# A change to a kernel

A Trainium2 kernel in raw Bass. Each change is traced through the code before it is run; then its result is given, and at the end why.

## The inputs

The reference program's inputs, by name, type and shape:

~~~text
L0_attn_x: float32 [4, 1024, 128]
L0_attn_Wq: float32 [128, 128]
L0_attn_bq: float32 [128]
L0_attn_Wk: float32 [128, 128]
L0_attn_bk: float32 [128]
L0_attn_Wv: float32 [128, 128]
L0_attn_bv: float32 [128]
L0_attn_Wo: float32 [128, 128]
L0_attn_bo: float32 [128]
L0_ffn_centroids: float32 [8, 128]
L0_ffn_ln_g: float32 [8, 128]
L0_ffn_ln_b: float32 [8, 128]
L0_ffn_W1: float32 [8, 128, 512]
L0_ffn_b1: float32 [8, 512]
L0_ffn_W2: float32 [8, 512, 128]
L0_ffn_b2: float32 [8, 128]
L1_attn_Wq: float32 [128, 1024]
L1_attn_Wk: float32 [128, 1024]
L1_attn_Wv: float32 [128, 1024]
L1_attn_Wproj: float32 [1024, 128]
L1_attn_q_rms_w: float32 [64]
L1_attn_k_rms_w: float32 [64]
L1_attn_omega: float32 [16]
L1_attn_u: float32 [16, 64]
L1_ffn_w1_w: float32 [512, 128]
L1_ffn_w1_s: float32 [512]
L1_ffn_w2_w: float32 [512, 128]
L1_ffn_w2_s: float32 [512]
L1_ffn_h1_w: float32 [512, 512]
L1_ffn_h1_s: float32 [512]
L1_ffn_h2_w: float32 [512, 512]
L1_ffn_h2_s: float32 [512]
L1_ffn_w3_w: float32 [128, 512]
L1_ffn_w3_s: float32 [128]
~~~

## The kernel

This version passes the check below. Parts that the changes do not touch are left out, as marked.

~~~python
from contextlib import ExitStack
from itertools import chain
import numpy as np
import concourse.bass as bass
from concourse import mybir
from concourse.alu_op_type import AluOpType as ALU
ACT = mybir.ActivationFunctionType
AX = mybir.AxisListType
F32 = mybir.dt.float32
F32R = mybir.dt.float32r
BF16 = mybir.dt.bfloat16
P = 128
BANK = 512
CHUNK = 512
TILES = CHUNK // P
EPS = 1e-5
POS = 64
# ... lines 18 to 20 left out
class Lane:
    def __init__(self, nc, engine, name, per):
        self.sem, self.engine, self.per, self.base, self.n = nc.alloc_semaphore(name), engine, per, per, 0
        if per:
            engine.sem_inc(self.sem, per)
    def begin(self, it):
        self.base, self.n = it * self.per + self.per, 0
    def did(self, instruction, k=1):
        instruction.then_inc(self.sem, k)
        self.n += k
        return self.n
    def need(self, engine, number):
        if not (isinstance(self.base, int) and self.base + number == 0):
            engine.wait_ge(self.sem, self.base + number)
def settle(*lanes):
    found, said = [x.n for x in lanes], [x.per for x in lanes]
    assert found == said, (found, said)
def interleave(main, side, n_main, n_side):
    given, left = 0.0, 0
    for n, _ in enumerate(main):
        given += n_side / n_main
        while left < given and next(side, "end") != "end":
            left += 1
        if left < given:
            left = given
    for _ in side:
        pass
def barrier(nc):
    nc.all_engine_barrier()
def sbuf(nc, ctx, name, shape, dt=F32):
    return ctx.enter_context(nc.sbuf_tensor(name, shape, dt))
def attention(nc, ps, const, tag, qh, ql, kh, kl, extra, v_of, y_of, groups, heads, seq):
    NB = 4
# ... lines 54 to 62 left out
    RING = 3
# ... lines 64 to 67 left out
    with ExitStack() as ctx:
        QA = [sbuf(nc, ctx, f"{tag}QA{b}", [P, heads, W], F32R) for b in range(NB)]
        KA = [sbuf(nc, ctx, f"{tag}KA{b}", [P, heads, W], F32R) for b in range(NB)]
        QB = [sbuf(nc, ctx, f"{tag}QB{b}", [P, heads, W], F32R) for b in range(NB)] if two else None
        KB = [sbuf(nc, ctx, f"{tag}KB{b}", [P, heads, W], F32R) for b in range(NB)] if two else None
        V = [sbuf(nc, ctx, f"{tag}V{b}", [P, IT, P]) for b in range(NB)]
# ... lines 74 to 77 left out
        spare = sbuf(nc, ctx, f"{tag}spare", [P, RING])
# ... lines 79 to 88 left out
        O = ps[:, 6, :]
        D = ps[:, 7, :]
        ld = [nc.alloc_semaphore(f"{tag}_loaded{b}") for b in range(NB)]
        s1_full = nc.alloc_semaphore(f"{tag}_s1_full")
        s1_free = nc.alloc_semaphore(f"{tag}_s1_free")
        mx_done = nc.alloc_semaphore(f"{tag}_mx_done")
        t_full = nc.alloc_semaphore(f"{tag}_t_full")
        neg_full = nc.alloc_semaphore(f"{tag}_neg_full")
        row_full = [nc.alloc_semaphore(f"{tag}_row_full{b}") for b in range(NB)]
        s2_full = nc.alloc_semaphore(f"{tag}_s2_full")
        p_full = nc.alloc_semaphore(f"{tag}_p_full")
        p_free = nc.alloc_semaphore(f"{tag}_p_free")
        s2_masked = nc.alloc_semaphore(f"{tag}_s2_masked")
        summed = nc.alloc_semaphore(f"{tag}_summed")
        d_copied = nc.alloc_semaphore(f"{tag}_d_copied")
        d_turned = nc.alloc_semaphore(f"{tag}_d_turned")
        r_full = nc.alloc_semaphore(f"{tag}_r_full")
        rb_full = nc.alloc_semaphore(f"{tag}_rb_full")
# ... lines 107 to 113 stand in the diff
        nc.vector.sem_inc(o_done, 1)
        DA = HC if two else 0
        if two:
            nc.gpsimd.sem_inc(summed, R)
            nc.tensor.sem_inc(d_turned, HC)
        for c in range(HC):
            nc.vector.sem_inc(stored[c], 16)
        def load(g, b, first=True, second=True):
            parts = []
            if first:
                parts += [(QA, r, s) for r, s in qh] + [(KA, r, s) for r, s in kh]
                if two:
                    parts += [(QB, r, s) for r, s in ql] + [(KB, r, s) for r, s in kl]
            if second:
                parts += [(KA if k else QA, r, s) for k, r, s in extra]
            for buf, (r0, r1), src in parts:
                nc.sync.dma_start(buf[b][r0:r1, :, :].bitcast(F32), src(g)).then_inc(ld[b], 16)
            if first:
                nc.sync.dma_start(V[b][:, :, :], v_of(g)).then_inc(ld[b], 16)
# ... lines 133 to 161 left out
            nc.tensor.transpose(S1[0][0:heads * IT, 0:P], mx[:, b % 2, :, :].rearrange("p h t -> p (h t)"), const["ident"][:, :]).then_inc(t_full, 1)
# ... lines 163 to 253 left out
                last = nc.tensor.matmul(D[:, t * P:(t + 1) * P], lhs, const["ident"][:, :], start=True, stop=True)
# ... lines 255 to 303 left out
        def step(g, r, b, r1, r2, more, most):
            b1, b2 = (b + 1) % NB, (b + 2) % NB
            ahead = Maxima(g + 2, r2, b2, most, more)
            block(g, r, b, 1, (g, b, 0), ahead, 0, 2 / 3 if more else 1)
            if more:
                block(g + 1, r1, b1, 0, (g, b, 1), ahead, 2 / 3, 1)
        def load_when_free(g, b):
# ... lines 311 to 334 stand in the diff
        ahead = Maxima(1, 0, 1)
        ahead.give(RING / CH)
        block(0, 0, 0, 0, None, ahead, RING / CH, 1)
# ... lines 338 to 346 left out
        for part in range(3):
            finish(groups - 1, NB - 1, 1, part)
        for c in range(HC):
            nc.sync.wait_ge(stored[c], 16 * (groups + 1))
        barrier(nc)
def layernorm(nc, V, A, x, out, stats, mv, rstd, eps, spare, after):
    V.need(nc.vector, after)
    for t in range(TILES):
        V.did(nc.vector.bn_stats(stats[:, t, :], x[:, t, :]))
    V.need(nc.vector, V.n)
# ... lines 357 to 371 stand in the diff
    n = T.did(last)
    T.need(nc.scalar, n)
# ... lines 374 to 437 stand in the diff
    PAIRS = HD // P
    with ExitStack() as ctx:
        wo = sbuf(nc, ctx, "mwo", [P, KC, P])
        bo = sbuf(nc, ctx, "mbo", [P, P])
        cent = sbuf(nc, ctx, "mcent", [P, experts])
        gT, bT = sbuf(nc, ctx, "mg", [P, experts]), sbuf(nc, ctx, "mb", [P, experts])
        w1 = sbuf(nc, ctx, "mw1", [P, experts, hidden])
        b1 = sbuf(nc, ctx, "mb1", [P, experts, FC])
        w2 = sbuf(nc, ctx, "mw2", [P, experts, FC, P])
        b2 = sbuf(nc, ctx, "mb2", [experts, P])
        wq, wk, wv = (sbuf(nc, ctx, f"m{n}", [P, HD]) for n in ("wq", "wk", "wv"))
        wqn, wkn = sbuf(nc, ctx, "mwqn", [P, 1]), sbuf(nc, ctx, "mwkn", [P, 1])
        u, kw = sbuf(nc, ctx, "mu", [heads, dim]), sbuf(nc, ctx, "mkw", [heads, dim])
        usq, us = sbuf(nc, ctx, "musq", [heads, dim]), sbuf(nc, ctx, "mus", [heads, 1])
        G = sbuf(nc, ctx, "mG", [P, heads])
        om, om1, slopes = (sbuf(nc, ctx, f"m{n}", [P, heads]) for n in ("om", "om1", "slopes"))
        iota = sbuf(nc, ctx, "miota", [P, TILES, experts])
        eps, spare = sbuf(nc, ctx, "meps", [P, 1]), sbuf(nc, ctx, "mspare", [P, 1])
# ... lines 456 to 462 stand in the diff
        top = sbuf(nc, ctx, "mtop", [P, TILES])
        eq, oh, ohn = (sbuf(nc, ctx, f"m{n}", [P, TILES, experts]) for n in ("eq", "oh", "ohn"))
        ohT = sbuf(nc, ctx, "mohT", [experts, CHUNK])
        h = sbuf(nc, ctx, "mh", [P, 2, FC, CHUNK])
        sq = sbuf(nc, ctx, "msq", [P, HD])
        ss = sbuf(nc, ctx, "mss", [P, 2 * heads])
        qk = sbuf(nc, ctx, "mqk", [P, 2, HD])
        v = sbuf(nc, ctx, "mval", [P, HD])
        high, low = sbuf(nc, ctx, "mhi", [P, 2, PAIRS, P], F32R), sbuf(nc, ctx, "mlo", [P, 2, PAIRS, P], F32R)
        z, zabs, g, gj = (sbuf(nc, ctx, f"m{n}", [P, TILES, heads]) for n in ("z", "zabs", "slope", "gj"))
# ... lines 473 to 531 stand in the diff
        nc.sync.sem_inc(out_g, 16)
        nc.sync.sem_inc(out_v, 16)
        nc.sync.sem_inc(out_qk, 64)
        def tiled(view):
            return view.rearrange("p (t d) -> p t d", d=P)
        def load(c, T, V, A):
            at = bass.ds(c * CHUNK, CHUNK)
            for lane in (T, V, A):
                lane.need(nc.sync, lane.n)
            nc.sync.dma_start(y[:, :, :], scr["y0"][:, at].rearrange("(k p) n -> p k n", p=P)).then_inc(c_in, 16)
            nc.sync.dma_start(x[:, :, :], ins["x"][at, :].rearrange("(t p) d -> p t d", p=P)).then_inc(c_in, 16)
        def before(c, T, V, A):
            V.need(nc.tensor, V.n)
            A.need(nc.tensor, A.n)
            nc.tensor.wait_ge(c_in, c * 32 + 32)
            nc.vector.wait_ge(c_in, c * 32 + 32)
            for t in range(TILES):
                for k in range(KC):
                    last = nc.tensor.matmul(ps[:, 4, t * P:(t + 1) * P], y[:, k, t * P:(t + 1) * P], wo[:, k, :],
                                            start=k == 0, stop=k == KC - 1)
                if t < TILES - 1:
                    yield
            pr = T.did(last)
            T.need(nc.vector, pr)
# ... lines 556 to 566 stand in the diff
                last = nc.tensor.matmul(ps[:, 6, t * experts:(t + 1) * experts], x1T[:, t * P:(t + 1) * P], cent[:, :],
                                        start=True, stop=True)
            lg = T.did(last)
# ... lines 570 to 598 left out
        def moe(T, V, A):
# ... lines 600 to 607 left out
            for e in range(experts + 1):
# ... lines 609 to 622 left out
                if e:
# ... lines 624 to 635 left out
                    for t in range(TILES):
                        acc_at = V.did(nc.vector.scalar_tensor_tensor(acc[:, t, :], ps[:, 2, t * P:(t + 1) * P], oh[:, t, d:d + 1],
                                                                      acc[:, t, :], ALU.mult, ALU.add))
                    yield
        def handover(T, V, A):
# ... lines 641 to 658 stand in the diff
            nc.sync.dma_start(jpos[:, :], ins["jpos"][bass.ds(c, 1), :, :].rearrange("a p t -> (a p) t")).then_inc(j_in, 16)
            V.need(nc.tensor, V.n)
            A.need(nc.tensor, A.n)
            for t in range(TILES):
                last = nc.tensor.matmul(ps[:, 7, t * heads:(t + 1) * heads], xT[:, t * P:(t + 1) * P], G[:, :], start=True, stop=True)
            gm = T.did(last)
# ... lines 665 to 671 stand in the diff
                    lane, n = out_at[k - 2]
                    lane.need(nc.tensor, n)
                bank = 3 + k % 2 * 2
                pair = ps[:, bank:bank + 2, :].rearrange("p a n -> p (a n)")
                for m in range(2):
                    last = nc.tensor.matmul(ps[:, bank + m, :], xT[:, t * P:(t + 1) * P], (wq, wk, wv)[kind][:, m * BANK:(m + 1) * BANK],
# ... lines 678 to 680 left out
                if kind == 2:
                    nc.scalar.wait_ge(out_v, c * 16 * TILES + (t + 1) * 16)
                    vc = A.did(nc.scalar.activation(v[:, :], pair, ACT.Copy))
                    A.need(nc.sync, vc)
                    nc.sync.dma_start(scr["v1"][at, :][t * P:(t + 1) * P, :], v[:, :]).then_inc(out_v, 16)
                    out_at[k] = A, vc
# ... lines 687 to 699 stand in the diff
                V.need(nc.vector, rc)
                to = qk[:, kind, :].rearrange("p (h d) -> p h d", d=dim)
                out_at[k] = V, V.did(nc.vector.tensor_tensor(to, pair.rearrange("p (h d) -> p h d", d=dim),
# ... lines 703 to 707 left out
            def transpose(k, half):
# ... lines 709 to 731 left out
                if kind == 1 and half == 1:
                    V.need(nc.sync, evac[-1])
                    for n, name in enumerate(("q1", "k1")):
                        for part, buf in enumerate((high, low)):
                            nc.sync.dma_start(scr[name][part, :, at][:, t * P:(t + 1) * P].rearrange("(k p) i -> p k i", p=P),
# ... lines 737 to 757 stand in the diff
            V.need(nc.vector, V.n)
            nc.vector.wait_ge(j_in, c * 16 + 16)
            V.did(nc.vector.tensor_tensor(gj[:, :, :], g[:, :, :], jpos[:, :].unsqueeze(2).to_broadcast([P, TILES, heads]), ALU.mult))
# ... lines 761 to 763 left out
            V.did(nc.vector.tensor_tensor(aug[:, :, 1, :], g[:, :, :], aug[:, :, 0, :].bitcast(F32), ALU.subtract))
            V.need(nc.vector, V.n)
            ag = V.did(nc.vector.tensor_tensor(aug[:, :, 3, :], gj[:, :, :], aug[:, :, 2, :].bitcast(F32), ALU.subtract))
# ... lines 767 to 797 stand in the diff
            for lane in (T, V, A):
                lane.begin(it - 1)
            for e in (nc.sync, nc.tensor, nc.vector, nc.scalar):
# ... lines 801 to 813 stand in the diff
        nc.sync.wait_ge(out_qk, 64 * (steps * TILES + 1))
        barrier(nc)
def final(nc, ps, const, ins, scr, result, tokens, hidden, kc):
    PER = {"T": 19, "V": 36, "A": 15}
    FC = hidden // P
    with ExitStack() as ctx:
        wp = sbuf(nc, ctx, "fwp", [P, kc, P])
        w1, w2 = sbuf(nc, ctx, "fw1", [P, hidden]), sbuf(nc, ctx, "fw2", [P, hidden])
        h1, h2 = sbuf(nc, ctx, "fh1", [P, FC, hidden]), sbuf(nc, ctx, "fh2", [P, FC, hidden])
        w3, s3 = sbuf(nc, ctx, "fw3", [P, FC, P]), sbuf(nc, ctx, "fs3", [P, P])
        sc = sbuf(nc, ctx, "fsc", [P, 4, FC])
        eps, spare = sbuf(nc, ctx, "feps", [P, 1]), sbuf(nc, ctx, "fspare", [P, 1])
        y, x = sbuf(nc, ctx, "fy", [P, kc, CHUNK]), sbuf(nc, ctx, "fx", [P, TILES, P])
        r, x3n, x3, x3l, res = (sbuf(nc, ctx, f"f{n}", [P, TILES, P]) for n in ("r", "x3n", "x3", "x3l", "res"))
# ... lines 828 to 843 stand in the diff
        def tiled(view):
            return view.rearrange("p (t d) -> p t d", d=P)
        def load(c, T, V, A):
            at = bass.ds(c * CHUNK, CHUNK)
            for lane in (T, V, A):
                lane.need(nc.sync, lane.n)
            nc.sync.dma_start(y[:, :, :], scr["y1"][:, at].rearrange("(k p) n -> p k n", p=P)).then_inc(c_in, 16)
            nc.sync.dma_start(x[:, :, :], scr["x2"][at, :].rearrange("(t p) d -> p t d", p=P)).then_inc(c_in, 16)
        def before(c, T, V, A):
            V.need(nc.tensor, V.n)
            A.need(nc.tensor, A.n)
            nc.tensor.wait_ge(c_in, c * 32 + 32)
            nc.vector.wait_ge(c_in, c * 32 + 32)
            for t in range(TILES):
                for k in range(kc):
                    last = nc.tensor.matmul(ps[:, 6, t * P:(t + 1) * P], y[:, k, t * P:(t + 1) * P], wp[:, k, :],
                                            start=k == 0, stop=k == kc - 1)
                if t < TILES - 1:
                    yield
# ... lines 863 to 869 stand in the diff
            turn(nc, T, A, x3n, ps[:, 7, :], xTn, ident)
            yield
# ... lines 872 to 908 left out
        def handover(T, V, A):
            for lane in (A, T, V):
                lane.need(nc.vector, lane.n)
            V.did(nc.vector.tensor_copy(x3l[:, :, :], x3[:, :, :]))
            V.need(nc.vector, V.n)
            V.did(nc.vector.tensor_copy(x3[:, :, :], x3n[:, :, :]))
            V.did(nc.vector.tensor_copy(xT[:, :], xTn[:, :]))
        def after(c, T, V, A):
            V.need(nc.tensor, V.n)
            A.need(nc.tensor, A.n)
            for t in range(TILES):
                for k in range(FC):
                    last = nc.tensor.matmul(ps[:, 5, t * P:(t + 1) * P], hd[:, k, t * P:(t + 1) * P], w3[:, k, :], start=k == 0, stop=k == FC - 1)
                if t % 2 and t < TILES - 1:
                    yield
            pr = T.did(last)
            yield
            T.need(nc.vector, pr)
            V.need(nc.vector, V.n)
            V.did(nc.vector.tensor_tensor(r[:, :, :], tiled(ps[:, 5, :]), s3[:, :].unsqueeze(1).to_broadcast([P, TILES, P]), ALU.mult))
# ... lines 929 to 935 stand in the diff
        def step(c, T, V, A, last_post, next_pre):
            if next_pre:
                load(c + 1, T, V, A)
# ... lines 939 to 952 stand in the diff
        T, V, A = lanes("l", PER["T"], PER["V"], PER["A"])
        with nc.Fori(1, steps - 1) as it:
# ... lines 955 to 963 left out
        final_lanes = lanes("e", 0, 0, 0)
        step(steps - 1, *final_lanes, True, False)
        for _ in after(steps - 1, *final_lanes):
            pass
        nc.sync.wait_ge(out, 16 * (steps + 1))
def build(nc, ins, result, B, S, upto=5):
    tokens = B * S
    H0, H1, DIM1 = 16, 16, 64
    D0 = P // H0
    ps = nc.alloc_psum_tensor("ps", [P, 8, BANK], F32)
    def scratch(name, shape):
        return nc.dram_tensor(name, shape, F32, kind="Internal").ap()
    scr = {"q0": scratch("s_q0", [2, P, tokens]), "k0": scratch("s_k0", [2, P, tokens]), "v0": scratch("s_v0", [tokens, 512]),
           "y0": scratch("s_y0", [512, tokens]), "x2": scratch("s_x2", [tokens, P]), "ku": scratch("s_ku", [H1, DIM1]),
           "q1": scratch("s_q1", [2, H1 * DIM1, tokens]), "k1": scratch("s_k1", [2, H1 * DIM1, tokens]),
           "v1": scratch("s_v1", [tokens, H1 * DIM1]), "g1": scratch("s_g1", [4 * H1, tokens]),
           "y1": scratch("s_y1", [H1 * DIM1, tokens]), "zero": scratch("s_zero", [4 * S])}
    with ExitStack() as ctx:
        const = {n: sbuf(nc, ctx, f"c_{n}", s, d) for n, s, d in (
            ("ident", [P, P], F32), ("identb", [P, P], BF16), ("mask_ji_add", [P, P], BF16), ("mask_ij", [P, BANK], BF16), ("mask_ji", [P, P], F32),
            ("ones", [P, 1], F32), ("zero", [P, BANK], F32), ("pick", [P, 4], F32))}
        c_in, c_set = nc.alloc_semaphore("c_in"), nc.alloc_semaphore("c_set")
# ... lines 986 to 1061 left out
def layout(a):
    f = np.float32
    x = a["L0_attn_x"]
    B, S, _ = x.shape
    E, _, F = a["L0_ffn_W1"].shape
# ... lines 1067 to 1070 left out
    wv = np.zeros((P, 16, 32), f)
    wv[:, :, 0:8] = a["L0_attn_Wv"].T.reshape(P, 16, 8)
    bv = np.zeros((16, 32), f)
# ... lines 1074 to 1076 left out
    wo = np.zeros((16, 32, P), f)
# ... lines 1078 to 1102 left out
    pos = np.arange(S, dtype=f) - f(S // 2)
# ... lines 1104 to 1106 left out
    k0 = np.zeros((P - POS, S), f)
# ... lines 1108 to 1113 left out
    o["iota"] = np.tile(np.arange(E, dtype=f) - E, (TILES, 1))
# ... lines 1115 to 1123 left out
    given, ins = {}, {}
    for name, a in arrays.items():
        given[f"in_{name}"] = np.ascontiguousarray(a)
        ins[name] = nc.dram_tensor(f"in_{name}", a.shape, mybir.dt.from_np(a.dtype), kind="ExternalInput").ap()
# ... lines 1128 to 1131 left out
~~~

## The check

Each version is built for the chip and then run in the instruction-level simulator with its race detector on. The run must end, and the outputs must be finite and agree with the reference within bounds. A version can fail by a data race, a semaphore race, a deadlock, NaN or inf, wrong values, a read of memory that it has not written, or a refusal by the build. The simulator fills memory that was never written with NaN and refuses most reads of bytes that still belong to an earlier tile.

## Change 1, to the kernel above

~~~diff
--- before.py
+++ after.py
@@ -107,7 +107,8 @@
         rb_copied = nc.alloc_semaphore(f"{tag}_rb_copied")
         o_done = nc.alloc_semaphore(f"{tag}_o_done")
         stored = [nc.alloc_semaphore(f"{tag}_stored{c}") for c in range(HC)]
-        setup, zeroed = nc.alloc_semaphore(f"{tag}_setup"), nc.alloc_semaphore(f"{tag}_zeroed")
+        setup = [nc.alloc_semaphore(f"{tag}_setup{b}") for b in range(NB)]
+        zeroed = [nc.alloc_semaphore(f"{tag}_zeroed{b}") for b in range(NB)]
         nc.vector.sem_inc(s1_free, RING)
         nc.scalar.sem_inc(p_full, RING)
         nc.tensor.sem_inc(p_free, R)
@@ -311,24 +312,21 @@
             nc.sync.wait_ge(p_free, (g - NB + 1) * U + R)
             load(g, b)
         for b in range(NB):
+            n = n_zero = 0
             load(b, b, second=False)
-        n = n_zero = 0
-        for b in range(NB):
             for buf, pos, engine, copy in ((QA, const["qpos"], nc.vector, nc.vector.tensor_copy), (KA, const["kpos"], nc.gpsimd, nc.scalar.copy)):
                 for h in range(heads):
-                    copy(buf[b][POS:P, h, :], pos[POS:P, :]).then_inc(setup, 1)
+                    copy(buf[b][POS:P, h, :], pos[POS:P, :]).then_inc(setup[b], 1)
                     n += 1
                 if not two:
-                    engine.memset(buf[b][32:POS, :, :].bitcast(F32), 0.0).then_inc(setup, 1)
+                    engine.memset(buf[b][32:POS, :, :].bitcast(F32), 0.0).then_inc(setup[b], 1)
                     n += 1
                     for h in range(0, heads, 2):
-                        nc.scalar.dma_start(buf[b][24:32, h:h + 2, :].bitcast(F32), const["zeros"].partition_broadcast(8)).then_inc(zeroed, 16)
+                        nc.scalar.dma_start(buf[b][24:32, h:h + 2, :].bitcast(F32), const["zeros"].partition_broadcast(8)).then_inc(zeroed[b], 16)
                         n_zero += 16
-        for engine in (nc.sync, nc.tensor):
-            engine.wait_ge(setup, n)
+            nc.sync.wait_ge(setup[b], n)
             if n_zero:
-                engine.wait_ge(zeroed, n_zero)
-        for b in range(NB):
+                nc.sync.wait_ge(zeroed[b], n_zero)
             load(b, b, first=False)
         nc.vector.sem_inc(neg_full, 1)
         Maxima(0, 0, 0, turn=False).give(1)
@@ -357,15 +355,24 @@
     nc.vector.memset(spare[:, 0:1], 0.0)
     for t in range(TILES):
         V.did(nc.vector.bn_aggr(mv[:, t, :], stats[:, t, :]))
-    V.need(nc.scalar, V.n)
-    A.did(nc.scalar.activation(rstd[:, :], mv[:, :, 1], ACT.Sqrt, bias=eps[:, 0:1]))
-    A.need(nc.vector, A.n)
+    varied = V.n
+    yield
+    V.need(nc.scalar, varied)
+    root = A.did(nc.scalar.activation(rstd[:, :], mv[:, :, 1], ACT.Sqrt, bias=eps[:, 0:1]))
+    yield
+    A.need(nc.vector, root)
     V.did(nc.vector.reciprocal(rstd[:, :], rstd[:, :]))
     V.need(nc.vector, V.n)
     for t in range(TILES):
         V.did(nc.vector.tensor_scalar(out[:, t, :], x[:, t, :], mv[:, t, 0:1], rstd[:, t:t + 1],
                                       ALU.subtract, ALU.mult))
     return V.n
+def at_once(steps):
+    while True:
+        try:
+            next(steps)
+        except StopIteration as end:
+            return end.value
 def turn(nc, T, A, src, bank, dst, ident):
     for t in range(TILES):
         last = nc.tensor.transpose(bank[:, t * P:(t + 1) * P], src[:, t, :], ident)
@@ -374,64 +381,102 @@
     return A.did(nc.scalar.activation(dst[:, :], bank, ACT.Copy))
 def project0(nc, ps, const, ins, scr, tokens, heads):
     scale = float(1.0 / np.sqrt(np.float32(P // heads)))
-    PER = {"T": 7, "V": 8, "A": 3}
+    chunks = tokens // CHUNK
+    STORES = 5
     with ExitStack() as ctx:
         wq, wk = sbuf(nc, ctx, "p0wq", [P, P]), sbuf(nc, ctx, "p0wk", [P, P])
         wv, bv = sbuf(nc, ctx, "p0wv", [P, BANK]), sbuf(nc, ctx, "p0bv", [P, BANK])
         bq, bk = sbuf(nc, ctx, "p0bq", [P, 1]), sbuf(nc, ctx, "p0bk", [P, 1])
-        x = sbuf(nc, ctx, "p0x", [P, TILES, P])
-        xT = sbuf(nc, ctx, "p0xT", [P, CHUNK])
-        full = sbuf(nc, ctx, "p0full", [P, 2, CHUNK])
-        high = sbuf(nc, ctx, "p0high", [P, 2, CHUNK], F32R)
-        low = sbuf(nc, ctx, "p0low", [P, 2, CHUNK], F32R)
-        v = sbuf(nc, ctx, "p0v", [P, TILES, BANK])
-        w_in, x_in, out = (nc.alloc_semaphore(f"p0_{s}") for s in ("w_in", "x_in", "out"))
-        T, V, A = Lane(nc, nc.tensor, "p0_T", PER["T"]), Lane(nc, nc.vector, "p0_V", PER["V"]), Lane(nc, nc.scalar, "p0_A", PER["A"])
+        x = sbuf(nc, ctx, "p0x", [P, 2, TILES, P])
+        xT = sbuf(nc, ctx, "p0xT", [P, 2, CHUNK])
+        full = sbuf(nc, ctx, "p0full", [P, 2, 2, CHUNK])
+        high = sbuf(nc, ctx, "p0high", [P, 2, 2, CHUNK], F32R)
+        low = sbuf(nc, ctx, "p0low", [P, 2, 2, CHUNK], F32R)
+        v = sbuf(nc, ctx, "p0v", [P, 2, TILES, BANK])
+        sem = lambda n: nc.alloc_semaphore(f"p0_{n}")
+        w_in, x_in, stored = sem("w_in"), [sem("x_in0"), sem("x_in1")], [sem("stored0"), sem("stored1")]
+        turned = sem("turned")
+        xT_full = sem("xT_full")
+        product = sem("product")
+        qk_full = sem("qk_full")
+        high_full = sem("high_full")
+        v_full = sem("v_full")
+        low_full = sem("low_full")
+        scaled = sem("scaled")
+        for engine, s, n in ((nc.tensor, turned, 2), (nc.scalar, xT_full, 2), (nc.tensor, product, 12), (nc.scalar, qk_full, 2),
+                             (nc.vector, v_full, 4), (nc.vector, low_full, 4), (nc.sync, stored[0], 16 * STORES),
+                             (nc.sync, stored[1], 16 * STORES)):
+            engine.sem_inc(s, n)
+        def load(c, r, p):
+            nc.sync.wait_ge(turned, c + 1)
+            nc.sync.dma_start(x[:, p, :, :], ins["x"][bass.ds(c * CHUNK, CHUNK), :].rearrange("(t p) d -> p t d", p=P)).then_inc(x_in[p], 16)
+        def transpose(c, r, p):
+            nc.tensor.wait_ge(x_in[p], r * 16 + 16)
+            nc.tensor.wait_ge(xT_full, c + 1)
+            for t in range(TILES):
+                last = nc.tensor.transpose(ps[:, p, t * P:(t + 1) * P], x[:, p, t, :], const["ident"][:, :])
+            last.then_inc(turned, 1)
+            nc.scalar.wait_ge(turned, c + 3)
+            nc.scalar.wait_ge(product, c * 6 + 6)
+            nc.scalar.activation(xT[:, p, :], ps[:, p, :], ACT.Copy).then_inc(xT_full, 1)
+        def project(c, r, p):
+            nc.tensor.wait_ge(xT_full, c + 3)
+            for n, w in enumerate((wq, wk)):
+                nc.tensor.wait_ge(qk_full, c * 2 + n + 1)
+                nc.tensor.matmul(ps[:, 2 + n, :], w[:, :], xT[:, p, :], start=True, stop=True).then_inc(product, 1)
+            for t in range(TILES):
+                nc.tensor.wait_ge(v_full, c * 4 + t + 1)
+                nc.tensor.matmul(ps[:, 4 + t, :], xT[:, p, t * P:(t + 1) * P], wv[:, :], start=True, stop=True).then_inc(product, 1)
+            nc.scalar.wait_ge(stored[p], (r + 1) * 16 * STORES)
+            nc.scalar.wait_ge(low_full, c * 2 + 2)
+            for n, (bias, factor) in enumerate(((bq, scale), (bk, 1.0))):
+                nc.scalar.wait_ge(product, c * 6 + n + 13)
+                nc.scalar.activation(full[:, p, n, :], ps[:, 2 + n, :], ACT.Identity, bias=bias[:, 0:1], scale=factor).then_inc(qk_full, 1)
+            for n in range(2):
+                nc.scalar.wait_ge(qk_full, c * 2 + n + 3)
+                nc.scalar.activation(high[:, p, n, :], full[:, p, n, :], ACT.Copy).then_inc(high_full, 1)
+            nc.vector.wait_ge(stored[p], (r + 1) * 16 * STORES)
+            for t in range(TILES):
+                nc.vector.wait_ge(product, c * 6 + t + 15)
+                nc.vector.tensor_tensor(v[:, p, t, :], ps[:, 4 + t, :], bv[:, :], ALU.add).then_inc(v_full, 1)
+            for n in range(2):
+                nc.vector.wait_ge(high_full, c * 2 + n + 1)
+                nc.vector.tensor_tensor(low[:, p, n, :], full[:, p, n, :], high[:, p, n, :].bitcast(F32), ALU.subtract).then_inc(low_full, 1)
+        def store(c, r, p):
+            at = bass.ds(c * CHUNK, CHUNK)
+            nc.sync.wait_ge(v_full, c * 4 + 8)
+            nc.sync.wait_ge(low_full, c * 2 + 6)
+            nc.sync.dma_start(scr["v0"][at, :].rearrange("(t p) n -> p t n", p=P), v[:, p, :, :]).then_inc(stored[p], 16)
+            for n, name in enumerate(("q0", "k0")):
+                nc.sync.dma_start(scr[name][0, :, at], high[:, p, n, :].bitcast(F32)).then_inc(stored[p], 16)
+                nc.sync.dma_start(scr[name][1, :, at], low[:, p, n, :].bitcast(F32)).then_inc(stored[p], 16)
+        load(0, 0, 0)
+        load(1, 0, 1)
         for d, s in ((wq, ins["wq0"]), (wk, ins["wk0"]), (wv, ins["wv0"]), (bq, ins["bq0"]), (bk, ins["bk0"]),
                      (bv, ins["bv0"].partition_broadcast(P))):
             nc.sync.dma_start(d[:, :], s).then_inc(w_in, 16)
+        transpose(0, 0, 0)
         nc.tensor.wait_ge(w_in, 96)
         nc.vector.wait_ge(w_in, 96)
-        nc.sync.sem_inc(out, 16 * 5)
-        with nc.Fori(0, tokens // CHUNK) as it:
-            for lane in (T, V, A):
-                lane.begin(it)
-            T.need(nc.sync, 0)
-            nc.sync.dma_start(x[:, :, :], ins["x"][bass.ds(it * CHUNK, CHUNK), :].rearrange("(t p) d -> p t d", p=P)).then_inc(x_in, 16)
-            nc.tensor.wait_ge(x_in, it * 16 + 16)
-            V.need(nc.tensor, 0)
-            A.need(nc.tensor, 0)
-            xt = turn(nc, T, A, x, ps[:, 0, :], xT, const["ident"][:, :])
-            A.need(nc.tensor, xt)
-            T.did(nc.tensor.matmul(ps[:, 1, :], wq[:, :], xT[:, :], start=True, stop=True))
-            k_at = T.did(nc.tensor.matmul(ps[:, 2, :], wk[:, :], xT[:, :], start=True, stop=True))
-            v_at = [T.did(nc.tensor.matmul(ps[:, 3 + t, :], xT[:, t * P:(t + 1) * P], wv[:, :], start=True, stop=True))
-                    for t in range(TILES)]
-            nc.vector.wait_ge(out, it * 16 * 5 + 16 * 5)
-            T.need(nc.vector, k_at)
-            V.did(nc.vector.tensor_scalar(full[:, 0, :], ps[:, 1, :], bq[:, 0:1], scale, ALU.add, ALU.mult))
-            f = V.did(nc.vector.tensor_scalar(full[:, 1, :], ps[:, 2, :], bk[:, 0:1], None, ALU.add))
-            V.need(nc.scalar, f)
-            A.did(nc.scalar.activation(high[:, 0, :], full[:, 0, :], ACT.Copy))
-            hi = A.did(nc.scalar.activation(high[:, 1, :], full[:, 1, :], ACT.Copy))
-            for t in range(TILES):
-                T.need(nc.vector, v_at[t])
-                V.did(nc.vector.tensor_tensor(v[:, t, :], ps[:, 3 + t, :], bv[:, :], ALU.add))
-            A.need(nc.vector, hi)
-            for n in range(2):
-                V.did(nc.vector.tensor_tensor(low[:, n, :], full[:, n, :], high[:, n, :].bitcast(F32), ALU.subtract))
-            V.need(nc.sync, V.n)
-            A.need(nc.sync, hi)
-            at = bass.ds(it * CHUNK, CHUNK)
-            nc.sync.dma_start(scr["v0"][at, :].rearrange("(t p) n -> p t n", p=P), v[:, :, :]).then_inc(out, 16)
-            for n, name in enumerate(("q0", "k0")):
-                nc.sync.dma_start(scr[name][0, :, at], high[:, n, :].bitcast(F32)).then_inc(out, 16)
-                nc.sync.dma_start(scr[name][1, :, at], low[:, n, :].bitcast(F32)).then_inc(out, 16)
-        settle(T, V, A)
-        nc.sync.wait_ge(out, 16 * 5 * (tokens // CHUNK + 1))
+        nc.vector.tensor_scalar(bq[:, :], bq[:, :], scale, None, ALU.mult).then_inc(scaled, 1)
+        nc.scalar.wait_ge(scaled, 1)
+        def pair(i, more):
+            for p in range(2):
+                c = i * 2 + p
+                if p == 0 or more:
+                    transpose(c + 1, i + p, 1 - p)
+                if more:
+                    load(c + 2, i + 1, p)
+                project(c, i, p)
+                store(c, i, p)
+        with nc.Fori(0, chunks // 2 - 1) as it:
+            pair(it, True)
+        pair(chunks // 2 - 1, False)
+        for p in range(2):
+            nc.sync.wait_ge(stored[p], 16 * STORES * (chunks // 2 + 1))
         barrier(nc)
 def middle(nc, ps, const, ins, scr, tokens, experts, hidden, heads, dim):
-    PER = {"T": 77, "V": 142, "A": 79}
+    PER = {"T": 77, "V": 143, "A": 79}
     KC = 4
     FC = hidden // P
     HD = heads * dim
@@ -456,7 +501,7 @@
         y, x = sbuf(nc, ctx, "my", [P, KC, CHUNK]), sbuf(nc, ctx, "mx0", [P, TILES, P])
         jpos = sbuf(nc, ctx, "mjpos", [P, TILES])
         r1 = sbuf(nc, ctx, "mr1", [P, TILES, P])
-        x1n, xn, accn, acc, x2 = (sbuf(nc, ctx, f"m{n}", [P, TILES, P]) for n in ("x1", "xn", "accn", "acc", "x2"))
+        x1n, xn, accn, acc, accl, x2 = (sbuf(nc, ctx, f"m{n}", [P, TILES, P]) for n in ("x1", "xn", "accn", "acc", "accl", "x2"))
         xT, x1T, xnTn, xnT = (sbuf(nc, ctx, f"m{n}", [P, CHUNK]) for n in ("xT", "x1T", "xnTn", "xnT"))
         xe = sbuf(nc, ctx, "mxe", [P, 2, CHUNK])
         stats, mv, rstd = sbuf(nc, ctx, "mst", [P, TILES, 6]), sbuf(nc, ctx, "mmv", [P, TILES, 2]), sbuf(nc, ctx, "mrs", [P, TILES])
@@ -473,59 +518,61 @@
         aug = sbuf(nc, ctx, "maug", [P, TILES, P // heads, heads], F32R)
         augT = sbuf(nc, ctx, "maugT", [4 * heads, CHUNK])
         sem = lambda n: nc.alloc_semaphore(f"m_{n}")
-        w_in, c_in, j_in = sem("w_in"), sem("c_in"), sem("j_in")
+        w_first, w_expert, w_rest, c_in, j_in = sem("w_first"), sem("w_expert"), sem("w_rest"), sem("c_in"), sem("j_in")
         out_x, out_g, out_v, out_qk = sem("out_x"), sem("out_g"), sem("out_v"), sem("out_qk")
         s0, s1 = sem("setup_v"), sem("setup_a")
-        weights = [(wo[:, :, :], ins["wo0"]), (bo[:, :], ins["bo0"].partition_broadcast(P)), (cent[:, :], ins["cent"]),
-                   (gT[:, :], ins["ln_g"]), (bT[:, :], ins["ln_b"]), (w1[:, :, :], ins["w1"]), (b1[:, :, :], ins["b1"]),
-                   (w2[:, :, :, :], ins["w2"]), (b2[:, :], ins["b2"]), (wq[:, :], ins["wq1"]), (wk[:, :], ins["wk1"]),
-                   (wv[:, :], ins["wv1"]), (wqn[:, :], ins["qn"]), (wkn[:, :], ins["kn"]), (u[:, :], ins["u"]),
-                   (kw[:, :], ins["kn_row"].partition_broadcast(heads)), (om[:, :], ins["omega"].partition_broadcast(P)),
-                   (slopes[:, :], ins["slopes"].partition_broadcast(P)),
-                   (iota[:, :, :], ins["iota"].partition_broadcast(P))]
-        for d, s in weights:
-            nc.sync.dma_start(d, s).then_inc(w_in, 16)
-        n_w = 16 * len(weights)
-        for e in (nc.tensor, nc.vector, nc.scalar):
-            e.wait_ge(w_in, n_w)
+        first_weights = [(wo[:, :, :], ins["wo0"]), (bo[:, :], ins["bo0"].partition_broadcast(P)), (cent[:, :], ins["cent"]),
+                         (b2[:, :], ins["b2"]), (iota[:, :, :], ins["iota"].partition_broadcast(P))]
+        expert_weights = [(gT[:, :], ins["ln_g"]), (bT[:, :], ins["ln_b"]), (w1[:, :, :], ins["w1"]), (b1[:, :, :], ins["b1"]),
+                          (w2[:, :, :, :], ins["w2"])]
+        other_weights = [(u[:, :], ins["u"]), (kw[:, :], ins["kn_row"].partition_broadcast(heads)), (wk[:, :], ins["wk1"]),
+                         (om[:, :], ins["omega"].partition_broadcast(P)), (slopes[:, :], ins["slopes"].partition_broadcast(P)),
+                         (wqn[:, :], ins["qn"]), (wkn[:, :], ins["kn"]), (wq[:, :], ins["wq1"]), (wv[:, :], ins["wv1"])]
+        n_rest = 16 * len(other_weights)
+        def fetch(weights, semaphore):
+            for d, s in weights:
+                nc.sync.dma_start(d, s).then_inc(semaphore, 16)
         dv, ac = [0], [0]
         def dve(ins_):
             dv[0] += 1
             ins_.then_inc(s0, 1)
             nc.vector.wait_ge(s0, dv[0])
-        def act(ins_):
-            ac[0] += 1
-            nc.vector.wait_ge(s1, ac[0])
-            return ins_
-        dve(nc.vector.memset(eps[:, :], EPS))
-        dve(nc.vector.memset(aug[:, :, :, :].bitcast(F32), 0.0))
-        dve(nc.vector.tensor_scalar(wqn[:, :], wqn[:, :], float(1.0 / np.sqrt(dim)), None, ALU.mult))
-        dve(nc.vector.tensor_tensor(usq[:, :], u[:, :], u[:, :], ALU.mult))
-        dve(nc.vector.tensor_reduce(us[:, :], usq[:, :], axis=AX.X, op=ALU.add))
-        nc.scalar.wait_ge(s0, dv[0])
-        nc.scalar.activation(us[:, :], us[:, :], ACT.Sqrt).then_inc(s1, 1)
-        nc.vector.wait_ge(s1, 1)
-        dve(nc.vector.tensor_scalar(us[:, :], us[:, :], 1e-6, None, ALU.max))
-        dve(nc.vector.reciprocal(us[:, :], us[:, :]))
-        dve(nc.vector.scalar_tensor_tensor(usq[:, :], u[:, :], us[:, 0:1], kw[:, :], ALU.mult, ALU.mult))
-        nc.sync.wait_ge(s0, dv[0])
-        nc.sync.dma_start(scr["ku"], usq[:, :]).then_inc(w_in, 16)
-        nc.sync.wait_ge(w_in, n_w + 16)
-        nc.sync.dma_start(sq[:, 0:HD], scr["ku"].rearrange("h d -> (h d)").partition_broadcast(P)).then_inc(w_in, 16)
-        nc.vector.wait_ge(w_in, n_w + 32)
-        dve(nc.vector.tensor_tensor(sq[:, 0:HD], sq[:, 0:HD], wk[:, :], ALU.mult))
-        dve(nc.vector.tensor_reduce(G[:, :], sq[:, 0:HD].rearrange("p (h d) -> p h d", d=dim), axis=AX.X, op=ALU.add))
-        dve(nc.vector.tensor_scalar(G[:, :], G[:, :], float(1.0 / np.sqrt(dim)), None, ALU.mult))
-        dve(nc.vector.scalar_tensor_tensor(om1[:, :], om[:, :], -1.0, om[:, :], ALU.mult, ALU.max))
-        nc.scalar.wait_ge(s0, dv[0])
-        nc.scalar.activation(om1[:, :], om1[:, :], ACT.Exp, scale=-1.0).then_inc(s1, 1)
-        nc.scalar.wait_ge(s1, 2)
-        nc.scalar.activation(om1[:, :], om1[:, :], ACT.Ln, bias=1.0).then_inc(s1, 1)
-        nc.vector.wait_ge(s1, 3)
-        dve(nc.vector.scalar_tensor_tensor(om[:, :], om[:, :], 0.0, om1[:, :], ALU.max, ALU.add))
-        dve(nc.vector.tensor_tensor(om[:, :], om[:, :], slopes[:, :], ALU.mult))
-        nc.tensor.wait_ge(s0, dv[0])
-        nc.scalar.wait_ge(s0, dv[0])
+        def prepare():
+            nc.vector.wait_ge(w_rest, n_rest)
+            nc.scalar.wait_ge(w_rest, n_rest)
+            dve(nc.vector.memset(aug[:, :, :, :].bitcast(F32), 0.0))
+            dve(nc.vector.tensor_scalar(wqn[:, :], wqn[:, :], float(1.0 / np.sqrt(dim)), None, ALU.mult))
+            dve(nc.vector.tensor_tensor(usq[:, :], u[:, :], u[:, :], ALU.mult))
+            dve(nc.vector.tensor_reduce(us[:, :], usq[:, :], axis=AX.X, op=ALU.add))
+            yield
+            nc.scalar.wait_ge(s0, dv[0])
+            nc.scalar.activation(us[:, :], us[:, :], ACT.Sqrt).then_inc(s1, 1)
+            yield
+            nc.vector.wait_ge(s1, 1)
+            dve(nc.vector.tensor_scalar(us[:, :], us[:, :], 1e-6, None, ALU.max))
+            dve(nc.vector.reciprocal(us[:, :], us[:, :]))
+            dve(nc.vector.scalar_tensor_tensor(usq[:, :], u[:, :], us[:, 0:1], kw[:, :], ALU.mult, ALU.mult))
+            yield
+            nc.sync.wait_ge(s0, dv[0])
+            nc.sync.dma_start(scr["ku"], usq[:, :]).then_inc(w_rest, 16)
+            nc.sync.wait_ge(w_rest, n_rest + 16)
+            nc.sync.dma_start(sq[:, 0:HD], scr["ku"].rearrange("h d -> (h d)").partition_broadcast(P)).then_inc(w_rest, 16)
+            yield
+            yield
+            nc.vector.wait_ge(w_rest, n_rest + 32)
+            dve(nc.vector.tensor_tensor(sq[:, 0:HD], sq[:, 0:HD], wk[:, :], ALU.mult))
+            dve(nc.vector.tensor_reduce(G[:, :], sq[:, 0:HD].rearrange("p (h d) -> p h d", d=dim), axis=AX.X, op=ALU.add))
+            dve(nc.vector.tensor_scalar(G[:, :], G[:, :], float(1.0 / np.sqrt(dim)), None, ALU.mult))
+            dve(nc.vector.scalar_tensor_tensor(om1[:, :], om[:, :], -1.0, om[:, :], ALU.mult, ALU.max))
+            nc.scalar.wait_ge(s0, dv[0])
+            nc.scalar.activation(om1[:, :], om1[:, :], ACT.Exp, scale=-1.0).then_inc(s1, 1)
+            yield
+            nc.scalar.wait_ge(s1, 2)
+            nc.scalar.activation(om1[:, :], om1[:, :], ACT.Ln, bias=1.0).then_inc(s1, 1)
+            yield
+            nc.vector.wait_ge(s1, 3)
+            dve(nc.vector.scalar_tensor_tensor(om[:, :], om[:, :], 0.0, om1[:, :], ALU.max, ALU.add))
+            dve(nc.vector.tensor_tensor(om[:, :], om[:, :], slopes[:, :], ALU.mult))
         ident = const["ident"][:, :]
         steps = tokens // CHUNK
         nc.sync.sem_inc(out_x, 16)
@@ -556,11 +603,11 @@
             V.did(nc.vector.tensor_tensor(r1[:, :, :], tiled(ps[:, 4, :]), x[:, :, :], ALU.add))
             V.need(nc.vector, V.n)
             V.did(nc.vector.tensor_tensor(r1[:, :, :], r1[:, :, :], bo[:, :].unsqueeze(1).to_broadcast([P, TILES, P]), ALU.add))
-            n1 = layernorm(nc, V, A, r1, x1n, stats, mv, rstd, eps, spare, V.n)
+            n1 = yield from layernorm(nc, V, A, r1, x1n, stats, mv, rstd, eps, spare, V.n)
             yield
             V.need(nc.tensor, n1)
             a = turn(nc, T, A, x1n, ps[:, 5, :], x1T, ident)
-            n = layernorm(nc, V, A, x1n, xn, stats, mv, rstd, eps, spare, n1)
+            n = yield from layernorm(nc, V, A, x1n, xn, stats, mv, rstd, eps, spare, n1)
             yield
             A.need(nc.tensor, a)
             for t in range(TILES):
@@ -641,18 +688,21 @@
             A.need(nc.vector, A.n)
             T.need(nc.vector, T.n)
             V.need(nc.vector, V.n)
+            V.did(nc.vector.tensor_copy(accl[:, :, :], acc[:, :, :]))
+            V.need(nc.vector, V.n)
             V.did(nc.vector.tensor_copy(acc[:, :, :], accn[:, :, :]))
             V.did(nc.vector.tensor_copy(oh[:, :, :], ohn[:, :, :]))
             V.did(nc.vector.tensor_copy(xnT[:, :], xnTn[:, :]))
         def ending(c, T, V, A):
             nc.vector.wait_ge(out_x, c * 16 + 16)
-            n2 = layernorm(nc, V, A, acc, x2, stats, mv, rstd, eps, spare, V.n)
+            n2 = yield from layernorm(nc, V, A, accl, x2, stats, mv, rstd, eps, spare, V.n)
             V.need(nc.sync, n2)
             nc.sync.dma_start(scr["x2"][bass.ds(c * CHUNK, CHUNK), :].rearrange("(t p) d -> p t d", p=P), x2[:, :, :]).then_inc(out_x, 16)
             V.need(nc.tensor, n2)
             A.need(nc.tensor, A.n)
-            a = turn(nc, T, A, x2, ps[:, 2, :], xT, ident)
-            A.need(nc.tensor, a)
+            yield
+            turn(nc, T, A, x2, ps[:, 7, :], xT, ident)
+            yield
         def after(c, T, V, A):
             at = bass.ds(c * CHUNK, CHUNK)
             V.need(nc.sync, V.n)
@@ -665,7 +715,7 @@
             T.need(nc.scalar, gm)
             zc = A.did(nc.scalar.activation(z[:, :, :].rearrange("p t h -> p (t h)"), ps[:, 7, 0:TILES * heads], ACT.Copy))
             items = [(t, kind) for t in range(TILES) for kind in range(3)]
-            out_at, turned, evac = {}, {}, []
+            out_at, turned, squared, rooted, evac = {}, {}, {}, {}, []
             def multiply(k):
                 t, kind = items[k]
                 if k >= 2:
@@ -687,13 +737,21 @@
                     return
                 if reduced:
                     V.need(nc.scalar, reduced[-1])
-                sqd = A.did(nc.scalar.activation(sq[:, 0:HD], pair, ACT.Square))
-                A.need(nc.vector, sqd)
+                squared[k] = A.did(nc.scalar.activation(sq[:, 0:HD], pair, ACT.Square))
+            def reduce(k):
+                t, kind = items[k]
+                A.need(nc.vector, squared[k])
                 ssn = ss[:, kind * heads:(kind + 1) * heads]
                 reduced.append(V.did(nc.vector.tensor_reduce(ssn, sq[:, 0:HD].rearrange("p (h d) -> p h d", d=dim), axis=AX.X, op=ALU.add)))
+            def root(k):
+                ssn = ss[:, items[k][1] * heads:(items[k][1] + 1) * heads]
                 V.need(nc.scalar, reduced[-1])
-                sr = A.did(nc.scalar.activation(ssn, ssn, ACT.Sqrt, scale=1.0 / dim, bias=eps[:, 0:1]))
-                A.need(nc.vector, sr)
+                rooted[k] = A.did(nc.scalar.activation(ssn, ssn, ACT.Sqrt, scale=1.0 / dim, bias=eps[:, 0:1]))
+            def scale(k):
+                t, kind = items[k]
+                pair = ps[:, 3 + k % 2 * 2:5 + k % 2 * 2, :].rearrange("p a n -> p (a n)")
+                ssn = ss[:, kind * heads:(kind + 1) * heads]
+                A.need(nc.vector, rooted[k])
                 rc = V.did(nc.vector.reciprocal(ssn, ssn))
                 if k >= 3:
                     T.need(nc.vector, turned[k - 3])
@@ -737,21 +795,33 @@
                                               buf[:, n, :, :].bitcast(F32)).then_inc(out_qk, 16)
             reduced = []
             for k in range(len(items) + 1):
+                normed = k < len(items) and items[k][1] < 2
                 if k < len(items):
                     multiply(k)
                 yield
                 if k:
                     transpose(k - 1, 0)
-                    yield
+                if normed:
+                    reduce(k)
+                yield
+                if normed:
+                    root(k)
+                yield
+                if k:
                     transpose(k - 1, 1)
-                    yield
+                if normed:
+                    scale(k)
+                yield
+        def gates(c, T, V, A):
+            at = bass.ds(c * CHUNK, CHUNK)
             V.need(nc.vector, V.n)
             z1 = V.did(nc.vector.scalar_tensor_tensor(zabs[:, :, :], z[:, :, :], -1.0, z[:, :, :], ALU.mult, ALU.max))
             V.need(nc.scalar, z1)
             A.did(nc.scalar.activation(zabs[:, :, :], zabs[:, :, :], ACT.Exp, scale=-1.0))
             A.need(nc.scalar, A.n)
-            A.did(nc.scalar.activation(zabs[:, :, :], zabs[:, :, :], ACT.Ln, bias=1.0))
-            A.need(nc.vector, A.n)
+            ln = A.did(nc.scalar.activation(zabs[:, :, :], zabs[:, :, :], ACT.Ln, bias=1.0))
+            yield
+            A.need(nc.vector, ln)
             V.did(nc.vector.scalar_tensor_tensor(g[:, :, :], z[:, :, :], 0.0, zabs[:, :, :], ALU.max, ALU.add))
             V.need(nc.vector, V.n)
             V.did(nc.vector.tensor_tensor(g[:, :, :], g[:, :, :], om[:, :].unsqueeze(1).to_broadcast([P, TILES, heads]), ALU.mult))
@@ -767,31 +837,44 @@
             yield
             V.need(nc.tensor, ag)
             for t in range(TILES):
-                last = nc.tensor.transpose(ps[:, 6, t * P:(t + 1) * P],
+                last = nc.tensor.transpose(ps[:, 3, t * P:(t + 1) * P],
                                            aug[:, t, :, :].rearrange("p a h -> p (a h)").bitcast(F32), ident)
             tr = T.did(last)
             T.need(nc.scalar, tr)
             nc.scalar.wait_ge(out_g, c * 16 + 16)
-            at_ = A.did(nc.scalar.activation(augT[:, :], ps[0:4 * heads, 6, :], ACT.Copy))
+            at_ = A.did(nc.scalar.activation(augT[:, :], ps[0:4 * heads, 3, :], ACT.Copy))
             A.need(nc.sync, at_)
             nc.sync.dma_start(scr["g1"][:, at], augT[:, :]).then_inc(out_g, 16)
             yield
-        def step(c, T, V, A, last_post, next_pre):
-            if next_pre:
+        def beside(c, T, V, A, more):
+            yield from ending(c - 1, T, V, A)
+            yield from after(c - 1, T, V, A)
+            last = [gates(c - 1, T, V, A)] + ([before(c + 1, T, V, A)] if more else [])
+            while last:
+                last = [stream for stream in last if next(stream, "end") != "end"]
+                yield
+        def step(c, T, V, A, side, n_side, more):
+            if more:
                 load(c + 1, T, V, A)
-            side = chain(*([after(c - 1, T, V, A)] if last_post else []), *([before(c + 1, T, V, A)] if next_pre else []))
-            interleave(moe(T, V, A), side, MOE_YIELDS, (AFTER_YIELDS if last_post else 0) + (BEFORE_YIELDS if next_pre else 0))
-            ending(c, T, V, A)
-            if next_pre:
-                handover(T, V, A)
-        MOE_YIELDS, AFTER_YIELDS, BEFORE_YIELDS = 8 * experts, 39, 8
+            interleave(moe(T, V, A), side, MOE_YIELDS, n_side)
+            handover(T, V, A)
+        MOE_YIELDS, SIDE_YIELDS, PREPARE_YIELDS = 8 * experts, 76, 20
         lanes = lambda tag, t, v, a: (Lane(nc, nc.tensor, f"m{tag}_T", t), Lane(nc, nc.vector, f"m{tag}_V", v), Lane(nc, nc.scalar, f"m{tag}_A", a))
         first = lanes("f", 0, 0, 0)
+        fetch(first_weights, w_first)
         load(0, *first)
-        for _ in before(0, *first):
-            pass
+        fetch(expert_weights, w_expert)
+        fetch(other_weights, w_rest)
+        dve(nc.vector.memset(eps[:, :], EPS))
+        dve(nc.vector.memset(acc[:, :, :], 0.0))
+        nc.scalar.wait_ge(s0, dv[0])
+        for engine in (nc.tensor, nc.vector):
+            engine.wait_ge(w_first, 16 * len(first_weights))
+        at_once(before(0, *first))
+        for engine in (nc.tensor, nc.vector, nc.scalar):
+            engine.wait_ge(w_expert, 16 * len(expert_weights))
         handover(*first)
-        step(0, *first, False, True)
+        step(0, *first, chain(prepare(), before(1, *first)), PREPARE_YIELDS, True)
         barrier(nc)
         T, V, A = lanes("l", PER["T"], PER["V"], PER["A"])
         with nc.Fori(1, steps - 1) as it:
@@ -801,13 +884,13 @@
                 for lane in (T, V, A):
                     if lane.engine is not e:
                         lane.need(e, 0)
-            step(it, T, V, A, True, True)
+            step(it, T, V, A, beside(it, T, V, A, True), SIDE_YIELDS, True)
         settle(T, V, A)
         barrier(nc)
         final_lanes = lanes("e", 0, 0, 0)
-        step(steps - 1, *final_lanes, True, False)
-        for _ in after(steps - 1, *final_lanes):
-            pass
+        step(steps - 1, *final_lanes, beside(steps - 1, *final_lanes, False), SIDE_YIELDS, False)
+        for part in (ending, after, gates):
+            at_once(part(steps - 1, *final_lanes))
         nc.sync.wait_ge(out_x, 16 * (steps + 1))
         nc.sync.wait_ge(out_g, 16 * (steps + 1))
         nc.sync.wait_ge(out_v, 16 * (steps * TILES + 1))
@@ -828,16 +911,13 @@
         xT, xTn = sbuf(nc, ctx, "fxT", [P, CHUNK]), sbuf(nc, ctx, "fxTn", [P, CHUNK])
         ha, hb, hc, hd = (sbuf(nc, ctx, f"f{n}", [P, FC, CHUNK]) for n in ("ha", "hb", "hc", "hd"))
         stats, mv, rstd = sbuf(nc, ctx, "fst", [P, TILES, 6]), sbuf(nc, ctx, "fmv", [P, TILES, 2]), sbuf(nc, ctx, "frs", [P, TILES])
-        w_in, c_in, out, s0 = (nc.alloc_semaphore(f"f_{n}") for n in ("w_in", "c_in", "out", "s0"))
-        weights = [(wp[:, :, :], ins["wproj"]), (w1[:, :], ins["fw1"]), (w2[:, :], ins["fw2"]), (h1[:, :, :], ins["fh1"]),
-                   (h2[:, :, :], ins["fh2"]), (w3[:, :, :], ins["fw3"]), (s3[:, :], ins["fs3"].partition_broadcast(P)),
-                   (sc[:, :, :], ins["fsc"])]
-        for d, s in weights:
-            nc.sync.dma_start(d, s).then_inc(w_in, 16)
+        wp_in, w_in, c_in, out, s0 = (nc.alloc_semaphore(f"f_{n}") for n in ("wp_in", "w_in", "c_in", "out", "s0"))
+        weights = [(w1[:, :], ins["fw1"]), (w2[:, :], ins["fw2"]), (sc[:, :, :], ins["fsc"]), (h1[:, :, :], ins["fh1"]),
+                   (h2[:, :, :], ins["fh2"]), (w3[:, :, :], ins["fw3"]), (s3[:, :], ins["fs3"].partition_broadcast(P))]
+        nc.sync.dma_start(wp[:, :, :], ins["wproj"]).then_inc(wp_in, 16)
+        nc.tensor.wait_ge(wp_in, 16)
         nc.vector.memset(eps[:, :], EPS).then_inc(s0, 1)
         nc.scalar.wait_ge(s0, 1)
-        for e in (nc.tensor, nc.vector, nc.scalar):
-            e.wait_ge(w_in, 16 * len(weights))
         nc.sync.sem_inc(out, 16)
         ident = const["ident"][:, :]
         steps = tokens // CHUNK
@@ -863,7 +943,7 @@
             pr = T.did(last)
             T.need(nc.vector, pr)
             V.did(nc.vector.tensor_tensor(r[:, :, :], tiled(ps[:, 6, :]), x[:, :, :], ALU.add))
-            n3 = layernorm(nc, V, A, r, x3n, stats, mv, rstd, eps, spare, V.n)
+            n3 = yield from layernorm(nc, V, A, r, x3n, stats, mv, rstd, eps, spare, V.n)
             yield
             yield
             V.need(nc.tensor, n3)
@@ -929,7 +1009,7 @@
             V.need(nc.vector, V.n)
             V.did(nc.vector.tensor_tensor(r[:, :, :], r[:, :, :], x3l[:, :, :], ALU.add))
             nc.vector.wait_ge(out, c * 16 + 16)
-            n4 = layernorm(nc, V, A, r, res, stats, mv, rstd, eps, spare, V.n)
+            n4 = yield from layernorm(nc, V, A, r, res, stats, mv, rstd, eps, spare, V.n)
             V.need(nc.sync, n4)
             nc.sync.dma_start(result[bass.ds(c * CHUNK, CHUNK), :].rearrange("(t p) d -> p t d", p=P), res[:, :, :]).then_inc(out, 16)
             yield
@@ -939,14 +1019,18 @@
             side = chain(*([after(c - 1, T, V, A)] if last_post else []), *([before(c + 1, T, V, A)] if next_pre else []))
             interleave(network(T, V, A), side, NETWORK_YIELDS, (AFTER_YIELDS if last_post else 0) + (BEFORE_YIELDS if next_pre else 0) + 1)
             handover(T, V, A)
-        NETWORK_YIELDS, AFTER_YIELDS, BEFORE_YIELDS = 2 * FC + 4 * FC, 3, 6
+        NETWORK_YIELDS, AFTER_YIELDS, BEFORE_YIELDS = 2 * FC + 4 * FC, 5, 8
         lanes = lambda tag, t, v, a: (Lane(nc, nc.tensor, f"f{tag}_T", t), Lane(nc, nc.vector, f"f{tag}_V", v), Lane(nc, nc.scalar, f"f{tag}_A", a))
         nc.vector.memset(x3[:, :, :], 0.0).then_inc(s0, 1)
         nc.vector.wait_ge(s0, 2)
         first = lanes("f", 0, 0, 0)
         load(0, *first)
+        for d, source in weights:
+            nc.sync.dma_start(d, source).then_inc(w_in, 16)
         for _ in before(0, *first):
             pass
+        for engine in (nc.tensor, nc.vector, nc.scalar):
+            engine.wait_ge(w_in, 16 * len(weights))
         handover(*first)
         step(0, *first, False, True)
         barrier(nc)
~~~

### Trace

1. Hunks in order.
- Attention: `setup` and `zeroed` become one semaphore per buffer, and the final wait moves from sync plus tensor to sync only.
- `layernorm` becomes a generator with two yields; `at_once` is added.
- `project0` is rewritten with two slots, counters `turned`, `xT_full`, `product`, `qk_full`, `high_full`, `v_full`, `low_full`, `stored[p]`, and PSUM banks 0 to 7.
- `middle`: V count 142 to 143, new `accl`, weights split over `w_first`, `w_expert`, `w_rest`, and setup moved into `prepare()`.
- `ending` becomes a side stream with its turn in bank 7; `multiply` is split into multiply/reduce/root/scale; `gates` uses bank 3 beside `before`.
- `final`: `wp_in` is split from `w_in`, with later waits.

2. Attention counts. `n = n_zero = 0` is reset per b, each copy and memset adds 1 to `setup[b]`, each zero DMA adds 16 to `zeroed[b]`, and sync waits for the full totals, so no partial meeting is possible. Vector, scalar and gpsimd do not wait on sync here, so there is no cycle. Does the tensor engine still follow the setup writes? It would do so through `ld[b]`, because the `first=False` DMAs issue after sync's waits. That holds if `extra` has entries; `parts += [... for k, r, s in extra]` gives none for an empty list. The arguments of both calls, and the tensor's waits, are in left-out lines. The point stays open and is not guessed.

3. `project0`, slots x and xT. `turned` starts at 2. `load(2)` waits 3, which is transpose 0 finished; generally load c waits c+1, transpose c-2. `transpose(c)` waits `xT_full` c+1 = 2+(c-1), so bank p was read for c-2. Scalar waits `turned` c+3 (this chunk) and `product` 6c+6 = 12+6(c-1), so the six matmuls of c-2 have read `xT[p]`. For c=0 these are 1, 3, 6 against starts 2, 2, 12. These close.

4. `project`. Bank 2+n waits `qk_full` 2c+n+1 = 2+2(c-1)+n+1, the read of c-1. Bank 4+t waits `v_full` 4c+t+1, likewise. Scalar waits `product` 6c+n+13 = 12+6c+n+1; vector waits 6c+t+15, the matmul at index 2+t. `low_full` 2c+2 = 4+2(c-1) frees `full[p]` and `high[p]` of c-2. `high_full` starts at 0 and is waited at 2c+n+1. `store` waits `v_full` 4c+8 and `low_full` 2c+6, both the end of chunk c; `high` is covered since `low` waited on it.

5. `stored[p]`: five DMAs of 16, start 80. Before refilling slot p at round r, both writers wait (r+1)*80, all stores of round r-1. The Trainium skill's DMA page warns that two DMAs in flight on one semaphore may fill each other's count; here the wait is for the whole group, and the next group cannot issue until both engines have passed it. The `x_in[p]` loads are separated by `turned`.

6. `project0` order. Pair i emits transpose 2i+1, load 2i+2, project and store 2i, then transpose 2i+2, load 2i+3, project and store 2i+1. Transpose 2i+2 needs a load already emitted on sync ahead of store 2i. The last pair omits loads and the transpose past the end. Every wait refers to an earlier emission, so no cycle appears. The final wait is 80*(chunks//2+1). Values: `scale*x + scale*bq` equals the old `(x+bq)*scale`; `bq` is scaled after `w_in` reaches 96, and scalar waits `scaled`, which also covers `bk`.

7. `layernorm` yields. Could another stream overwrite `stats`, `mv` or `rstd` in the gap? `beside` runs `ending` and `after` to their ends with `yield from`, and only then `before`; `gates` touches none of them. In `final` the `chain` is sequential. `varied` and `root` are captured, so the waits name the right instructions.

8. `middle` weights. The printed part of `before(0)` reads `wo`, `bo` and `cent`, all behind `w_first`; where `b2` and `iota` are read stays in left-out lines. Experts wait `w_expert`. Nothing makes tensor wait `w_rest`, but its users `wq`, `wk`, `wv`, `G` run in `after`, first inside the loop, past `barrier(nc)`; vector has waited 144 and then 176 before that barrier. In `prepare` `w_rest` goes 144, 160, 176; sync waits 160 between the two DMAs, and `s1` goes 1, 2, 3 with matching waits. `interleave` drains the generator.

9. `accl`. The first handover copies `acc`, which the new memset filled, so no unwritten read occurs. Step 0's handover moves chunk 0 to `accl`, and step 1's `ending(0)` reads it while moe changes `acc`. The last step hands over too, then `ending(steps-1)` reads its own chunk. One V instruction more gives 143; T and A work only moves place. The `accl` growth is 2 KiB per partition.

10. Bank 7 in `ending`: `after` already used bank 7 beside moe. Its turn is read by scalar before `after`'s `A.need(nc.tensor, A.n)` lets the `G` matmuls in. That wait also covers `xT`, replacing the removed one.

11. Split normalisation. `sq` is written at k, `reduce(k)` comes before `multiply(k+1)`, whose square waits `reduced[-1]`. `scale(k)` waits `rooted[k]`; `out_at[k]` is set before `multiply(k+2)` uses it; `turned[k-3]` is set in iteration k-2. For k=0, 1, 2 the latter is skipped; at k=11 (kind 2) no reduce follows.

12. `gates` beside `before`. `gates` writes bank 3 after `V.need(nc.tensor, ag)`; its last pair reader is k=10, whose vector scale follows its scalar square. `before` uses banks 4, 5, 6 in printed lines and starts with `A.need(nc.tensor, A.n)`, covering k=11. The next `after` waits A before bank 3 again. The tail of `before` is left out.

13. `final`: tensor waits `wp_in`; the printed `before(0)` reads only `wp` among the weights; all three engines wait 112 on `w_in` ahead of the network. The added yields alter pacing only, since the side drains before handover.

14. Weighing: the printed counters, slots and banks are all consistent. The riskiest new access is tensor reading `QA`/`KA` after losing its `setup` wait; the line that would close it is `load(b, b, first=False)` behind sync's waits, provided `extra` supplies a DMA. If it does not, a data race would be met first. The forecast is a pass, with that reservation.

Verdict before the run: it passes the check (chance of passing: 66 in 100).

### Result

The version passed the check.

## Why change 1 passed

A near version read memory that it had not written, or went out of bounds:

~~~text
RuntimeError: Attempt to read data for sbuf tensor macc (id: 85) accessed memory that's potentially conflicting with
  - a0QA3 (line 51, 
~~~

From that version to this one:

~~~diff
--- before.py
+++ after.py
@@ -867,4 +867,5 @@
         fetch(other_weights, w_rest)
         dve(nc.vector.memset(eps[:, :], EPS))
+        dve(nc.vector.memset(acc[:, :, :], 0.0))
         nc.scalar.wait_ge(s0, dv[0])
         for engine in (nc.tensor, nc.vector):
~~~

The rule comes from the check and the near version's message: the checker refuses most reads of bytes that still belong to an earlier tensor. Without its new memset, the change would add such a read. `handover` now begins with `tensor_copy(accl[:, :, :], acc[:, :, :])`, while the old one only overwrote `acc` from `accn`.

In the passing version `dve(nc.vector.memset(acc[:, :, :], 0.0))` precedes `at_once(before(0, *first))` and `handover(*first)`. `dve` increments `s0` and makes the vector engine wait for that value, so the later copy on that engine reads written zeros.

The near version differs only by lacking that memset. Its message names `macc`, in bytes conflicting with `a0QA3`, a query buffer of an earlier attention stage. The reading instruction is not printed in the message; it is likely the first handover's copy, because moe's reads of `acc` are issued only after that handover has written it.

By the code, the zeros never reach an output: step 0's own handover refills `accl` before `ending(0)` reads it. On a chip the near version would therefore likely copy stale bytes that nothing uses (not run).

The trace in hindsight. The forecast was right. Step 9 decided it: "The first handover copies `acc`, which the new memset filled, so no unwritten read occurs." The near version confirms that this memset is necessary. Its 2 KiB for `accl` recounts as 4 × 128 × 4 bytes.

The recounted 80, 112, 144/160/176 and the `project0` offsets all hold.

Step 14 named the `QA`/`KA` wait as the riskiest access instead of `acc`. Steps 2, 8 and 12 left doubts on left-out lines: `extra`, the readers of `b2` and `iota`, and the tail of `before`. The pass shows that none of them made the simulator object, and settles nothing about a chip.

To carry over. When a handover gains a copy out of a buffer that it formerly only overwrote, check what wrote that buffer before the very first handover, even if the copied value is discarded.
